# A change to a kernel

A Trainium2 kernel in raw Bass. Each change is traced through the code before it is run; then its result is given, and at the end why.

## The inputs

From the reference program:

~~~python
kernel_name = 'mk_adaln_d1_jaxref_r8_b6ec93'
~~~

The reference program's inputs, by name, type and shape:

~~~text
L0_attn_x: float32 [1, 2048, 128]
L0_attn_Wq: float32 [128, 1024]
L0_attn_bq: float32 [1024]
L0_attn_Wk: float32 [128, 256]
L0_attn_bk: float32 [256]
L0_attn_Wv: float32 [128, 256]
L0_attn_bv: float32 [256]
L0_attn_Wo: float32 [1024, 128]
L0_attn_bo: float32 [128]
L0_ffn_gate: float32 [128, 8]
L0_ffn_experts_w1: float32 [8, 128, 512]
L0_ffn_experts_w2: float32 [8, 512, 128]
L0_ffn_experts_w3: float32 [8, 128, 512]
L0_c: float32 [1, 128]
L0_wmod: float32 [128, 768]
~~~

## The kernel

This version passes the check below. Parts that the changes do not touch are left out, as marked.

~~~python
from contextlib import ExitStack
import numpy as np
import concourse.bass as bass
from concourse import mybir
ALU = mybir.AluOpType
ACT = mybir.ActivationFunctionType
AX = mybir.AxisListType
F32 = mybir.dt.float32
F32R = mybir.dt.float32r
BF16 = mybir.dt.bfloat16
P = 128
BANK = 512
HEAD = 64
HALF = HEAD // 2
# ... lines 15 to 18 left out
def rotary_tables(tokens):
    inv_freq = (1.0 / np.float32(ROPE_BASE) ** (np.arange(0, HEAD, 2, dtype=np.float32) / np.float32(HEAD)))
# ... lines 21 to 35 left out
def block_kernel(nc, x_in, Wq, bq, Wk, bk, Wv, bv, Wo, bo, gate, w1, w2, w3, c, wmod,
                 cos, sin, ident_in, causal_in, out):
    T, E = x_in.shape[1], x_in.shape[2]
    GROUPS = Wk.shape[1] // HEAD
    QH = Wq.shape[1] // HEAD // GROUPS
    PAIRS = QH // 2
    TILES = T // P
    QK = (QH + 1) * HEAD
    QKV = QK + HEAD
    NX, INNER = w1.shape[0], w1.shape[2]
    IT = INNER // P
    SLOT_TILES = 2 * TILES + NX
    SLOT_QUADS, Y_ROWS = 4, 16
    ROW = E + 4
    W_FIRST, W_STEP, FIRST, TOKEN = range(E, ROW)
    Y_SPACE = 3 * T + SLOT_TILES * P
    TB = BANK // P
    SCORE_BANKS, RING_BANKS, KEY_SLOTS = 2, 4, 5
    CHUNKS = TILES // TB
    LEAD = 2 * TB
    EARLY, EARLY_LOWS, LOW_ROWS = TILES - TB, 3, 9
    EARLY_SLOTS = (2 * EARLY * P - NX * (P - 1) + P - 1) // P // TB * TB
    SCALE = float(HEAD) ** -0.5
    assert E == P and SCALE == 0.125 and QH == 4
    PAIR_STEPS = range(CHUNKS * PAIRS)
    N_J = CHUNKS * PAIRS
# ... lines 62 to 68 stand in the diff
            return x[1]
        return {"pv": 2.1, "qmax": 1.5, "proj": 3.0, "low": 3.0, "qk": 3.5, "poolsum": 0.01, "maxed": 0.25,
# ... lines 71 to 81 stand in the diff
                ("low", i + 2), ("low", i + 3)]
    def turned(ch):
        return [("qk", ch * TB + t) for t in range(TB)]
    def tail_steps(J):
        steps = [("sum", J, m, piece) for m in range(2) for piece in range(3)]
        steps += [("rowsum", J), ("norm", J)]
        return steps + ([("out", J // PAIRS)] if J % PAIRS == PAIRS - 1 else [])
    def diag_steps(J):
        if J // PAIRS == CHUNKS - 1:
            return [("diagsum", J, m, part) for m in range(2) for part in range(2)]
        return [("poolsum", J, m, J // PAIRS) for m in range(2)]
    main = []
    starts, pending = [], []
    for J in PAIR_STEPS:
        starts.append(len(main))
        for q in range(J // PAIRS + 1):
            for r in range(TB):
                main += [("s", J, q, r, 0), ("s", J, q, r, 1)]
                if q < J // PAIRS and r % 2 == 0:
# ... lines 101 to 104 left out
                if r == (1 if q < J // PAIRS else 0) and q > 1:
                    if q < CHUNKS - 1:
                        main += [("poolsum", J, m, q - 1) for m in range(2)]
                    else:
                        main += [("quadsum", J, m, q - 1, part) for m in range(2) for part in range(TB)]
                pending.append(("pv", J, q, r))
    starts.append(len(main))
    before = np.cumsum([0.0] + [weight(x) for x in main])
    begin = [float(before[k]) for k in starts]
    begin += [begin[-1] + x for x in begin[1:3]]
    paired = [k for k in range(1, len(main)) if main[k][0] == main[k - 1][0] == "pv"]
    for k in paired:
        before[k] = before[k - 1]
    def place(items, lo, hi):
        at = [begin[int(x)] + (x % 1) * (begin[int(x) + 1] - begin[int(x)]) for x in (lo, hi)]
        ends = np.cumsum([weight(x) for x in items])
        return [(at[0] + (at[1] - at[0]) * float(end - weight(x) / 2) / float(ends[-1]), x)
                for x, end in zip(items, ends)]
    def merge(*placed):
# ... lines 124 to 131 stand in the diff
        place(max_steps(6), 4.89, 5.72), place(max_steps(7), 5.77, 6.8),
        place(diag_steps(6) + tail_steps(6), 7.0, 7.48),
    ] + [place([("qmax", J, 1)], J - 0.03, J - 0.02) for J in range(2, N_J)]\
      + [place(diag_steps(J), J + 1.02, J + 1.1) for J in range(5)]\
      + [place(tail_steps(J), J + 1.36, J + 2.02) for J in range(5)]
# ... lines 137 to 143 stand in the diff
        place(diag_steps(7), 8.03, 8.4), place(tail_steps(7), 8.45, 9.3),
    ]
    last_pair = [
        place(diag_steps(5), 6.03, 6.06), place(tail_steps(5), 6.08, 6.36),
        place([("ln_stats", 0)], 6.4, 6.41), place([("ln_dev", 0)], 6.5, 6.51), place([("ln_scale", 0)], 6.52, 6.53),
        place([("ln_turn", r) for r in range(CHUNKS - 1)], 6.62, 6.68),
        place([("router", 0)], 6.72, 6.73), place([("route_exp", 0)], 6.8, 6.81), place([("count", 0)], 6.82, 6.83),
        place([("send", t) for t in range(EARLY)], 6.85, 7.6),
        place([("weights", e) for e in range(EARLY_LOWS)], 7.55, 7.7),
        [(begin[end] + 1e-3, ("rowpart", end - 1, k)) for k in range(TB)],
        [(begin[end] + 2e-3, ("rowpart", end - 1, TB + k)) for k in range(TB)],
        [(begin[end] + 3e-3, x) for x in (("rowsum", end - 1), ("norm", end - 1))],
    ]
    def sums_of_last(order):
        kept = []
        for p, x in order:
            if x[0] in ("poolsum", "quadsum") and x[1] == end - 1:
                continue
            kept.append((p, x))
            if x[0] == "pv" and x[1] == end - 1 and x[2] in (1, 2):
                kept += [(p, ("quadsum", end - 1, m, x[2], x[3])) for m in range(2)]
        return kept
    def group_order(*more):
        return [y for items in ([(float(b), x) for b, x in zip(before, main) if x[0] != "gap"], [(begin[end], x) for x in pending],
                                *side, *more) for y in items]
    def of_group(order, g):
        per_group = {"proj": TILES, "low": TILES, "qk": TILES, "out": CHUNKS}
        alone = ("modulation", "norm_x", "turn_x", "ln_stats", "ln_scale", "ln_dev", "ln_turn", "router", "route_exp", "count", "send",
                 "weights")
        return [x if x[0] in alone else (x[0], x[1] + g * per_group.get(x[0], N_J)) + x[2:] for x in order]
    lead_in = []
    maxima_first = max_steps(end) + [("qmax", end, 1)] + max_steps(end + 1) + [("qmax", end + 1, 1)]
# ... lines 176 to 188 left out
    for g in range(GROUPS):
        order = group_order(*next_group) if g < GROUPS - 1 else sums_of_last(group_order(*last_pair))
        at = [(p + g * begin[end], x) for (p, _), x in zip(order, of_group([x for _, x in order], g))]
        placed.append(at)
    steps += merge(*placed)
    class Counts:
        def __init__(self, order):
            self.order = order
            self.at = {}
            number = {}
            for x in order:
                self.at[x] = number.setdefault(x[0], 0)
                number[x[0]] += 1
            self.number = number
            self.slot_at, self.engine_of = {}, []
# ... lines 204 to 210 stand in the diff
                    self.engine_of.append(engine)
            self.vector_links = sum((x[0] == "maxed" and x[1] % N_J >= PAIRS)
                                    + (x[0] == "sum" and x[1] % N_J not in range(PAIRS) and x[3] == 1)
                                    + 2 * (x[0] == "rowsum")
                                    for x in order)
        def emptied(self, key):
            n = self.slot_at[key]
            return self.engine_of[n], self.engine_of[:n + 1].count(self.engine_of[n])
    def local(J):
        return J % N_J // PAIRS
    QUADS = 7
    quad_of, quad_owner = {}, []
    for x in steps:
        if x[0] == "s" and x[3] == 0:
            _, J, q, _, m = x
# ... lines 226 to 230 left out
    with ExitStack() as ctx:
        def sb(name, shape, dt=F32):
            return ctx.enter_context(nc.sbuf_tensor(name, shape, dt))
        def sem(name):
            return ctx.enter_context(nc.semaphore(name))
        PS = ctx.enter_context(nc.psum_tensor("PS", [P, 8, BANK], F32))
        SCORES, RING, AV = 0, 2, 6
        ident = sb("ident", [P, P])
        ident16 = sb("ident16", [P, P], BF16)
        causal16 = sb("causal16", [P, 2, P], BF16)
        lower = sb("lower", [P, TILES * (P + HALF + HEAD) + 2 * GROUPS * QKV + 6 * QK])
# ... lines 242 to 249 left out
        cos_sb, sin_sb = in_lower(TILES, HALF), in_lower(TILES, HEAD)
        qkv_sb, rotated = in_lower(2, QK), in_lower(2, QK)
# ... lines 252 to 254 left out
        wo_sb = sb("wo_sb", [P, GROUPS, PAIRS, E])
        c_sb = sb("c_sb", [P, 1])
        ones = sb("ones", [P, HEAD])
        gate_sb = sb("gate_sb", [P, NX])
        modcol = sb("modcol", [P, 4])
        gates = sb("gates", [P, 2, E])
        XA = sb("XA", [P, TILES, E])
        stats = sb("stats", [P, TILES, 6])
        moments = sb("moments", [P, TILES, 2])
        rstd = sb("rstd", [P, TILES])
        QT_W, QMT_W, KT_W = 2 * QH * BANK, QH * BANK, 2 * KEY_SLOTS * BANK
        QMAX_W, QS_W, KS_W = 2 * TB * QH * P, TB * QH * 2 * HEAD, TB * 2 * P
        store = sb("store", [P, KS_W + QMAX_W + QS_W + QT_W + QMT_W + KT_W], F32R)
        area = {}
        at = 0
        for name, words in (("k_split", KS_W), ("q_max", QMAX_W), ("q_split", QS_W), ("QT", QT_W), ("QMT", QMT_W),
                            ("KT", KT_W)):
            area[name] = store[:, at:at + words]
            at += words
        QT = area["QT"].rearrange("p (c h n) -> p c h n", c=2, h=QH)
        QMT = area["QMT"].rearrange("p (h n) -> p h n", h=QH)
        KT = area["KT"].rearrange("p (a n) -> p a n", a=2)
# ... lines 277 to 289 stand in the diff
        attnT = sb("attnT", [P, PAIRS, BANK])
        full = sb("full", [P, QUADS, TB, BANK])
        diag = sb("diag", [P, 2, TB, BANK])
        X = full[:, 0].rearrange("p a b -> p (a b)").rearrange("p (i e) -> p i e", e=E)
        flat = full[:, :].rearrange("p q a b -> p (q a b)")
        normed = flat[:, 3 * TB * BANK:4 * TB * BANK].rearrange("p (i e) -> p i e", e=E)
        wmod_sb = full[:, 1].rearrange("p a b -> p (a b)")[:, 0:6 * E]
        causal = full[:, 2, 0, 0:2 * P].rearrange("p (a b) -> p a b", b=P)
        silu_c, bo_sb, gate_bo = (full[:, 2, 1, n * P:(n + 1) * P] for n in range(3))
        gate_abs, gate_sign = (full[:, 2, 2, n * 2 * E:(n + 1) * 2 * E].rearrange("p (a b) -> p a b", b=E)
                               for n in range(2))
        BLANK_QUAD = 4
        blank = flat[:, BLANK_QUAD * TB * BANK:BLANK_QUAD * TB * BANK + SLOT_TILES * ROW].rearrange("p (k e) -> p k e", e=ROW)
        h_parts = store[:, 0:4 * BANK].rearrange("p (b a n) -> p b a n", b=2, a=2)
        parts_of = store[:, 4 * BANK:4 * BANK + NX * 4 * INNER].rearrange("p (x w a n) -> p x w a n", x=NX, w=2, a=2)
        free_at, free_to = [0], 5 * TB * BANK
# ... lines 306 to 342 left out
        place_of, second = small(2, EARLY), small(EARLY)
# ... lines 344 to 350 left out
        TABLES = [tables_of(lower[:, beats_at:hT_early_at]), tables_of(in_full(EARLY * NX * NX))]
# ... lines 352 to 355 left out
        load_of, full_tiles, until, limit, first, jump, left, spill, until_late = (small(NX) for _ in range(9))
        past, after_all = small(SLOT_TILES - EARLY_SLOTS), small(SLOT_TILES - EARLY_SLOTS)
        mask16 = sb("mask16", [P, EARLY, NX], BF16)
        slot_of = sb("slot_of", [P, 2, TILES], mybir.dt.uint32)
        expert_of = sb("expert_of", [P, SLOT_TILES], mybir.dt.int32)
        back_to = sb("back_to", [P, SLOT_TILES], mybir.dt.uint32)
# ... lines 362 to 373 left out
        ring_filled, ring_act, ring_dve, vector_chain = (
            sem("ring_filled"), sem("ring_act"), sem("ring_dve"), sem("vector_chain"))
# ... lines 376 to 397 left out
        back_ready, ld_y = sem("back_ready"), [sem("ld_y%d" % k) for k in range(CHUNKS)]
# ... lines 399 to 402 left out
        PROJECTIONS = ((Wq, bq, slice(0, QH * HEAD)), (Wk, bk, slice(QH * HEAD, QK)), (Wv, bv, slice(QK, QKV)))
        ring_sem = {"act": ring_act, "dve": ring_dve}
        n = Counts(steps)
        TURN_BANK, LATE_BANK = AV, AV + 1
        assert LAST % 2 == 1
# ... lines 408 to 410 left out
        def row_of(t):
            return [rows[:, t - tiles[0], :] for _, parts in BATCH for tiles, rows in parts if t in tiles][0]
# ... lines 413 to 424 left out
        def _(sp):
            def load_x(tiles, landed):
                sp.dma_start(X[:, tiles], x_in[0].rearrange("(i p) e -> p i e", p=P)[:, tiles]).then_inc(landed, 16)
            load_x(slice(0, LEAD), ld_x[0])
            sp.dma_start(wmod_sb[:], wmod).then_inc(ld_mod, 16)
            load_x(slice(LEAD, TILES), ld_x[1])
# ... lines 431 to 433 left out
            sp.dma_start(wo_sb[:], Wo.rearrange("(g j p) e -> p g j e", p=P, j=PAIRS))\
              .then_inc(ld_const, 16)
            for w, b, at in PROJECTIONS:
                width = at.stop - at.start
                sp.dma_start(wqkv[:, 1:GROUPS, at], w.rearrange("e (g n) -> e g n", g=GROUPS)[:, 1:GROUPS]).then_inc(ld_attn, 16)
                sp.dma_start(bqkv[:, 1:GROUPS, at], b[width:GROUPS * width].rearrange("(g n) -> g n", n=width)
                             .partition_broadcast(P)).then_inc(ld_attn, 16)
            sp.dma_start(cos_sb[:, LEAD:TILES], cos.rearrange("p (i d) -> p i d", d=HALF)[:, LEAD:TILES]).then_inc(ld_attn, 16)
            sp.dma_start(sin_sb[:, LEAD:TILES], sin.rearrange("p (i d) -> p i d", d=HEAD)[:, LEAD:TILES]).then_inc(ld_attn, 16)
# ... lines 443 to 466 left out
            sp.wait_ge(ring_filled, n.slot_at["rowsum", LAST - 1] + 1)
            sp.wait_ge(quad_added, n.at["quadsum", LAST, 1, 1, TB - 1] + 1)
# ... lines 469 to 471 left out
            sp.wait_ge(ring_filled, n.slot_at["rowsum", LAST] + 1)
# ... lines 473 to 483 left out
            for ch in range(CHUNKS):
                for choice in range(2):
                    first = (choice * TILES + ch * TB) * P
                    sp.dma_start(returned[:, choice, ch * TB:(ch + 1) * TB],
                                 made.ap()[first:first + TB * P].rearrange("(i p) e -> p i e", p=P)).then_inc(ld_y[ch], 16)
            for ch in range(CHUNKS):
# ... lines 490 to 492 left out
            sp.wait_ge(stored, CHUNKS * 16)
        @block.gpsimd
        def _(pool):
# ... lines 496 to 500 left out
            nc.gpsimd.memset(k_split[:, :, 1, HEAD:HEAD + 1].bitcast(F32), 1.0)
            nc.gpsimd.memset(k_split[:, :, 1, HEAD + 1:P].bitcast(F32), 0.0)
            nc.gpsimd.memset(q_max[:, :, :, :, HEAD + 1:P].bitcast(F32), 0.0)
# ... lines 504 to 513 left out
            def walk():
                for x in n.order:
# ... lines 516 to 519 left out
                    elif x[0] == "poolsum":
                        _, J, m, q = x
# ... lines 522 to 543 left out
            def rotary(x):
# ... lines 545 to 551 left out
                qk = qkv_sb[:, i % 2, :].rearrange("p (h n) -> p h n", n=HEAD)
                rc = rot_cos[:].rearrange("p (h n) -> p h n", n=HEAD)
                rs = rot_sin[:].rearrange("p (h n) -> p h n", n=HEAD)
                ro = rotated[:, i % 2].rearrange("p (h n) -> p h n", n=HEAD)
                halves = 2 * (QH + 1)
# ... lines 557 to 559 left out
                for lo, hi in ((0, HALF), (HALF, HEAD)):
                    sn = sin_sb[:, i:i + 1, lo:hi].broadcast_to([P, QH + 1, HALF])
                    done = link(nc.gpsimd.tensor_tensor(rs[:, :, lo:hi], qk[:, :, HALF - lo:HEAD - lo], sn, ALU.mult))
# ... lines 563 to 575 left out
            for e in POOL_LOWS:
                pool.wait_ge(w_rounded, e + 1)
                nc.gpsimd.tensor_tensor(parts_of[:, e, :, 1, :], raw[:, e], parts_of[:, e, :, 0, :].bitcast(F32),
                                        ALU.subtract).then_inc(low_pool, 1)
            def split_rows(q):
                width = len(quad_tiles(q)) * P
                pool.wait_ge(x_rounded, q + 1)
                nc.gpsimd.tensor_tensor(h_parts[:, q % 2, 1, 0:width], hT_full[:, q % 2, 0:width],
                                        h_parts[:, q % 2, 0, 0:width].bitcast(F32), ALU.subtract).then_inc(x_split, 1)
# ... lines 585 to 601 left out
        def _(act):
            act.dma_start(c_sb[:], c.rearrange("a e -> e a")).then_inc(ld_c, 16)
            act.dma_start(ident[:], ident_in).then_inc(ld_ident, 16)
            for w, b, at in PROJECTIONS:
                width = at.stop - at.start
                act.dma_start(wqkv[:, 0, at], w[:, 0:width]).then_inc(ld_first, 16)
                act.dma_start(bqkv[:, 0, at], b[0:width].partition_broadcast(P)).then_inc(ld_first, 16)
            act.dma_start(cos_sb[:, 0:LEAD], cos.rearrange("p (i d) -> p i d", d=HALF)[:, 0:LEAD]).then_inc(ld_first, 16)
            act.dma_start(sin_sb[:, 0:LEAD], sin.rearrange("p (i d) -> p i d", d=HEAD)[:, 0:LEAD]).then_inc(ld_first, 16)
# ... lines 611 to 614 left out
            def deviation_of_x(batch):
                t = slice(batch * LEAD, (batch + 1) * LEAD)
# ... lines 617 to 638 left out
            def weights_rounded(e):
                act.wait_ge(ld_w13[e], 32)
                if e == 0:
                    act.wait_ge(ring_filled, n.slot_at["qmax", LAST, 1] + 1)
                nc.scalar.copy(parts_of[:, e, :, 0, :], raw[:, e]).then_inc(w_rounded, 1)
            def ring_to(dst, key, width, shape=None):
                slot = n.slot_at[key]
                act.wait_ge(ring_filled, slot + 1)
                src = PS[:, RING + slot % RING_BANKS, 0:width]
# ... lines 648 to 650 left out
            def exps(x):
                _, J, q, r, m = x
                ch = local(J)
                bank = SCORES + n.at[x] % SCORE_BANKS
                if q < ch:
                    k = quad_of[J, m, q]
                    if r == 0 and k >= QUADS:
                        oJ, om, oq = quad_owner[k - QUADS]
                        if oq >= local(oJ) - 1:
                            act.wait_ge(ring_filled, n.slot_at["rowsum", oJ] + 1)
# ... lines 661 to 667 left out
                    act.wait_ge(scores_ready, n.at[x] + 1)
                    nc.scalar.activation(full[:, k % QUADS, r, :], PS[:, bank, :], ACT.Exp).then_inc(probs_ready, 1)
                else:
                    if r == 0 and J > 0:
                        act.wait_ge(pv_done, n.at["pv", J - 1, local(J - 1), TB - 1] + 1)
                        if ("poolsum", J - 1, m, local(J - 1)) in n.at:
                            act.wait_ge(pool_added, n.at["poolsum", J - 1, m, local(J - 1)] + 1)
                        else:
                            act.wait_ge(diag_added, n.at["diagsum", J - 1, m, 1] // 2 + 1)
                    act.wait_ge(scores_ready, n.at[x] + 1)
                    nc.scalar.activation(diag[:, m, r, r * P:BANK], PS[:, bank, r * P:BANK], ACT.Exp)\
                      .then_inc(probs_ready, 1)
            def round_parts(x):
                b, ch = x[1] % TB, x[1] // TB
                act.wait_ge(rotated_ready, n.at[x] + 1)
                if ("k", x[1] - TB) in n.slot_at:
# ... lines 684 to 690 stand in the diff
                for x in n.order:
                    if x[0] == "low":
                        round_parts(x)
                    elif x[0] == "turn_x":
                        modulated_x(x[1])
                    elif x[0] == "qk":
                        i = x[1] % TILES
                        ch, t = divmod(i, TB)
                        ring_to(QT[:, ch % 2, :, t * P:(t + 1) * P], ("q",) + x[1:], QH * P, QH)
                        ring_to(KT[:, :, key_at(x[1]):key_at(x[1]) + P], ("k",) + x[1:], 2 * P, 2)
                    elif x[0] == "qmax":
                        ring_to(QMT[:, 2 * (x[1] % PAIRS) + x[2], :], x, BANK)
                    elif x[0] == "s":
                        exps(x)
                    elif x[0] == "ln_dev":
                        deviation(0)
                    elif x[0] == "ln_turn":
                        act.wait_ge(ring_filled, n.slot_at[x] + 1)
# ... lines 709 to 715 left out
            def turned_rows(q):
                width = len(quad_tiles(q)) * P
# ... lines 718 to 721 left out
                nc.scalar.activation(hT_full[:, q % 2, 0:width], PS[:, TURN_BANK, 0:width], ACT.Identity,
                                     bias=modcol[:, 2:3], scale=modcol[:, 3:4]).then_inc(x_scaled, 1)
                nc.scalar.activation(h_parts[:, q % 2, 0, 0:width], PS[:, TURN_BANK, 0:width], ACT.Identity,
# ... lines 725 to 728 left out
            def hidden_out(k):
# ... lines 730 to 732 left out
                nc.scalar.copy(hidden_T[:, k % 2].rearrange("p t n -> p (t n)"), PS[:, 4, :]).then_inc(hidden_copied, 1)
# ... lines 734 to 750 left out
        def _(dve):
# ... lines 752 to 763 left out
            def variance(tiles):
                t = slice(tiles[0], tiles[-1] + 1)
                nc.vector.tensor_scalar(moments[:, t, 1], moments[:, t, 1], LN_EPS, None, ALU.add)\
                  .then_inc(var_ready, 1)
            def normalise(source, to, tiles, part):
                t = slice(tiles[0], tiles[-1] + 1)
                dve.wait_ge(std_ready, part)
                link(nc.vector.reciprocal(rstd[:, t], rstd[:, t]))
                for i in tiles:
                    last = nc.vector.tensor_scalar(to(i)[:, 0:E], source[:, i, :], moments[:, i, 0:1],
                                                   rstd[:, i:i + 1], ALU.subtract, ALU.mult)
                    if i % TB == TB - 1:
                        last.then_inc(norm_ready, 1)
            def modulation(part):
                if part == 0:
                    dve.wait_ge(ld_const, 48)
                    dve.wait_ge(ld_attn, 128)
                    scale_queries(slice(1, GROUPS))
# ... lines 782 to 793 left out
                elif part == 1:
                    nc.vector.tensor_tensor(XA[:], X[:], gate_bo[:].unsqueeze(1).broadcast_to([P, TILES, E]), ALU.add)
                else:
                    for g in range(GROUPS):
                        last = nc.vector.tensor_tensor(wo_sb[:, g], wo_sb[:, g],
                                                       gates[:, 0:1, :].broadcast_to([P, PAIRS, E]), ALU.mult)
                    last.then_inc(mod_ready, 1)
            def scale_queries(groups):
                for t in (wqkv, bqkv):
                    q_cols = t[:, groups, 0:QH * HEAD]
# ... lines 804 to 806 left out
            tile_stats(X, range(LEAD))
# ... lines 808 to 811 left out
            normalise(X, lambda i: normed[:, i, :], range(LEAD), 1)
            dve.wait_ge(ld_first, 128)
            scale_queries(slice(0, 1))
            dve.wait_ge(ld_x[1], 16)
            tile_stats(X, range(LEAD, TILES))
# ... lines 817 to 819 left out
            nc.vector.tensor_copy(ident16[:], ident[:])
            nc.vector.tensor_copy(causal16[:], causal[:]).then_inc(masks_ready, 1)
# ... lines 822 to 827 left out
            def step(x):
                def ring_wait(key):
                    dve.wait_ge(ring_filled, n.slot_at[key] + 1)
                    return RING + n.slot_at[key] % RING_BANKS
                kind = x[0]
                if kind == "norm_x":
                    normalise(X, lambda i: normed[:, i, :], range(LEAD, TILES), 2)
                elif kind == "modulation":
                    modulation(x[1])
                elif kind == "ln_stats":
                    dve.wait_ge(ring_dve, n.emptied(("out", GROUPS * CHUNKS - 2))[1])
                    tile_stats(XA, range(EARLY))
                    variance(range(EARLY))
                    dve.wait_ge(pv_done, n.at["pv", LAST - N_J, CHUNKS - 1, TB - 1] + 1)
                    dve.wait_ge(ring_filled, n.slot_at["k", GROUPS * TILES - 1] + 1)
# ... lines 843 to 845 left out
                elif kind == "router":
                    bank = ring_wait(x)
                    ranks(0, PS[:, bank, 0:EARLY * NX], ring_dve)
                elif kind == "count":
                    weights(0)
                    bank = ring_wait(x)
                    early_places(PS[:, bank])
                elif kind == "weights":
                    weights_low(x[1])
                elif kind == "proj":
                    g, i = divmod(x[1], TILES)
                    bank = ring_wait(x)
                    if n.at[x] >= 2:
                        dve.wait_ge(rotated_ready, n.at[x] - 1)
                    nc.vector.tensor_tensor(qkv_sb[:, i % 2, :], PS[:, bank, 0:QK],
                                            bqkv[:, g, 0:QK], ALU.add)\
                      .then_inc(proj_added, 1)
                    nc.vector.tensor_tensor(V[:, values(x[1]), :], PS[:, bank, QK:QKV], bqkv[:, g, QK:QKV], ALU.add)\
                      .then_inc(ring_dve, 1)
# ... lines 865 to 892 stand in the diff
                    dve.wait_ge(pv_done, n.at["pv", J, q, k] + 1)
                    if q > 1:
                        if ("poolsum", J, m, q - 1) in n.at:
                            dve.wait_ge(pool_added, n.at["poolsum", J, m, q - 1] + 1)
                        else:
                            dve.wait_ge(quad_added, n.at["quadsum", J, m, q - 1, k] + 1)
                    a, b = quad_of[J, m, q] % QUADS, quad_of[J, m, q - 1] % QUADS
                    nc.vector.tensor_tensor(full[:, a, k], full[:, a, k], full[:, b, k], ALU.add).then_inc(quad_added, 1)
                elif kind == "diagsum":
                    _, J, m, part = x
                    ch = local(J)
                    acc = full[:, acc_quad(J, m)]
                    if part == 0:
                        dve.wait_ge(probs_ready, n.at["s", J, ch, TB - 1, m] + 1)
                        dve.wait_ge(quad_added, n.at["quadsum", J, m, ch - 1, TB - 1] + 1)
                    for r in ((0, 3), (1, 2))[part]:
# ... lines 909 to 912 left out
                elif kind == "sum":
                    _, J, m, piece = x
# ... lines 915 to 931 left out
                elif kind == "rowsum":
                    J = x[1]
                    bank = ring_wait(x)
                    nc.vector.transpose(sum_cols[:], PS[:, bank, :]).then_inc(ring_dve, 1)
                    dve.wait_ge(ring_dve, n.emptied(x)[1])
# ... lines 937 to 939 left out
                elif kind == "norm":
                    J = x[1]
                    dve.wait_ge(pv_done, n.at["pv", J, local(J), TB - 1] + 1)
                    nc.vector.tensor_tensor(attnT[:, J % PAIRS, :], PS[:, AV + J % 2, :], inv_rows[:], ALU.mult)\
                      .then_inc(attn_ready, 1)
                elif kind == "out":
                    bank = ring_wait(x)
                    ch = x[1]
                    i = ch % CHUNKS * TB
                    rows = XA[:, i:i + TB, :].rearrange("p a b -> p (a b)")
                    nc.vector.tensor_tensor(rows, rows, PS[:, bank, :], ALU.add).then_inc(ring_dve, 1)
            dve.wait_ge(pads_ready, 1)
            def weights_low(e):
                dve.wait_ge(w_rounded, e + 1)
                nc.vector.tensor_tensor(parts_of[:, e, :, 1, :], raw[:, e], parts_of[:, e, :, 0, :].bitcast(F32),
                                        ALU.subtract).then_inc(low_dve, 1)
            def tables():
# ... lines 957 to 960 left out
                nc.vector.scalar_tensor_tensor(out=earlier16, in0=causal16[:, 1, :], scalar=0.0, in1=ident16[:],
                                               op0=ALU.is_ge, op1=ALU.subtract)
                nc.vector.tensor_scalar(ones16, causal16[:, 0, :], 0.0, 1.0, ALU.mult, ALU.add).then_inc(masks16_ready, 1)
            def per_expert(t, n_tiles):
                return t.unsqueeze(1).broadcast_to([P, n_tiles, NX])
            def ranks(batch, logits_ps, taken):
# ... lines 967 to 969 left out
                link(nc.vector.reduce_max(best[:, 0:nt], logits_ps.rearrange("p (t x) -> p t x", x=NX), AX.X))
# ... lines 971 to 978 left out
                nc.vector.tensor_tensor(lg, lg, best[:, 0:nt].unsqueeze(2).broadcast_to([P, nt, NX]),
                                        ALU.subtract).then_inc(logits_ready, 1)
                link(nc.vector.tensor_reduce(rank[:, 0:nt].rearrange("p t x -> p (t x)"),
                                             bt.rearrange("p t a b -> p (t a) b"), AX.X, ALU.add))
                nc.vector.tensor_scalar(mask16[:, 0:nt], rank[:, 0:nt], 1.5, None, ALU.is_lt).then_inc(chosen, 1)
            def weights(batch):
                tiles, row_parts = BATCH[batch]
                nt, picked = len(tiles), TABLES[batch][6]
                rk, tw, ts, sec = rank[:, 0:nt], tok_w[:, 0:nt], tok_sum[:, 0:nt], second[:, 0:nt]
# ... lines 988 to 991 left out
                nc.vector.reduce_sum(ts, tw, AX.X)
# ... lines 993 to 996 left out
                for part, rows in row_parts:
                    at = slice(part[0] - tiles[0], part[-1] + 1 - tiles[0])
                    nc.vector.reduce_sum(rows[:, :, FIRST], picked[:, 1, at], AX.X)
                link(nc.vector.reduce_sum(best[:, 0:nt], picked[:, 0, 0:nt], AX.X))
                nc.vector.scalar_tensor_tensor(out=sec, in0=best[:, 0:nt], scalar=-2.0, in1=ts, op0=ALU.mult, op1=ALU.add)
                link(nc.vector.reciprocal(ts, ts))
                for part, rows in row_parts:
                    at = slice(part[0] - tiles[0], part[-1] + 1 - tiles[0])
# ... lines 1005 to 1007 left out
            def place_rows(batch, counts):
# ... lines 1009 to 1014 left out
                link(nc.vector.tensor_tensor(pl, c3, per_expert(first, nt), ALU.add))
# ... lines 1016 to 1020 left out
                link(nc.vector.reduce_sum(place_of[:, :, 0:nt], picked[:, :, 0:nt], AX.X))
                nc.vector.tensor_copy(slot_of[:, :, tiles[0]:tiles[-1] + 1], place_of[:, :, 0:nt]).then_inc(slots_ready, 1)
            def up_to(batch, t, to):
                below = TABLES[batch][3]
                link(nc.vector.tensor_tensor(below, upto, t.unsqueeze(1).broadcast_to([P, NX, NX]), ALU.mult))
                link(nc.vector.reduce_sum(to, below, AX.X))
            def owners(batch, tiles, bounds, to):
# ... lines 1028 to 1032 left out
                link(nc.vector.reduce_sum(to, of, AX.X))
            def early_places(bank):
                half, over = EARLY * NX, TABLES[0][1]
                link(nc.vector.tensor_reduce(load_of, bank[:, half:2 * half].rearrange("p (t x) -> p x t", x=NX), AX.X, ALU.add))
# ... lines 1037 to 1040 left out
                link(nc.vector.reduce_sum(full_tiles, over, AX.X))
                up_to(0, full_tiles, until)
                nc.vector.tensor_scalar(limit, full_tiles, float(P), None, ALU.mult)
                nc.vector.tensor_tensor(first, until, full_tiles, ALU.subtract)
                link(nc.vector.scalar_tensor_tensor(out=spill, in0=numbers[:, 0:NX], scalar=until[:, NX - 1:NX], in1=until,
                                                    op0=ALU.add, op1=ALU.subtract))
                nc.vector.tensor_scalar(jump, spill, float(P), None, ALU.mult)
                nc.vector.tensor_tensor(left, load_of, limit, ALU.subtract)
                link(nc.vector.tensor_scalar(first, first, float(P), None, ALU.mult))
                place_rows(0, bank[:, 0:half])
                dve.sem_inc(ring_dve, 1)
                owners(0, range(EARLY_SLOTS), until, owner_of[:, 0:EARLY_SLOTS])
                nc.vector.tensor_copy(expert_of[:, 0:EARLY_SLOTS], owner_of[:, 0:EARLY_SLOTS]).then_inc(owners_ready, 1)
            def late_tables(bank):
                half, over = TB * NX, TABLES[1][1]
                link(nc.vector.tensor_reduce(load_of, bank[:, half:2 * half].rearrange("p (t x) -> p x t", x=NX), AX.X, ALU.add))
# ... lines 1057 to 1061 left out
                link(nc.vector.reduce_sum(spill, over[:, :, 0:NX], AX.X))
                up_to(1, spill, until_late)
                nc.vector.tensor_scalar(limit, left, -1.0, float(P), ALU.mult, ALU.add)
                nc.vector.tensor_scalar(first, numbers[:, 0:NX], until[:, NX - 1:NX], float(P), ALU.add, ALU.mult)
                link(nc.vector.tensor_tensor(jump, until_late, spill, ALU.subtract))
                nc.vector.tensor_tensor(first, first, left, ALU.add)
                link(nc.vector.tensor_tensor(jump, jump, numbers[:, 0:NX], ALU.subtract))
                link(nc.vector.tensor_scalar(jump, jump, float(NX - 1), float(P), ALU.add, ALU.mult))
            def late_owners():
# ... lines 1071 to 1073 left out
                nc.vector.tensor_scalar(past, numbers[:, EARLY_SLOTS:SLOT_TILES], total, None, ALU.subtract)
# ... lines 1075 to 1087 left out
            for x in n.order:
                if x[0] == "rowpart":
# ... lines 1090 to 1093 left out
            def addresses(q):
                dve.wait_ge(fetched[q % SLOT_QUADS], (q // SLOT_QUADS + 1) * 16)
                tiles = slice(quad_tiles(q)[0], quad_tiles(q)[-1] + 1)
# ... lines 1097 to 1149 left out
            for ch in range(CHUNKS):
# ... lines 1151 to 1155 left out
        def _(pe):
# ... lines 1157 to 1182 left out
            def step(x):
                def ring_bank(key):
                    k = n.slot_at[key]
                    if k >= RING_BANKS:
                        engine = n.engine_of[k - RING_BANKS]
                        need(ring_sem[engine], n.engine_of[:k - RING_BANKS + 1].count(engine))
                    return RING + k % RING_BANKS
# ... lines 1190 to 1196 left out
                elif kind == "proj":
                    need(hT_ready, x[1] % TILES // TB + 1)
                    need(q_scaled, 1 + (x[1] >= TILES))
                    nc.tensor.matmul(PS[:, ring_bank(x), 0:QKV], hT[:, x[1] % TILES, :],
                                     wqkv[:, x[1] // TILES, :], start=True, stop=True).then_inc(ring_filled, 1)
                elif kind == "qk":
                    i = x[1]
                    need(low_ready, n.at["low", i] + 1)
                    bank = ring_bank(("q", i))
                    for h in range(QH):
                        last = nc.tensor.transpose(PS[:, bank, h * P:(h + 1) * P],
                                                   q_split[:, i % TB, h].rearrange("p a b -> p (a b)").bitcast(F32),
                                                   ident[:])
                    last.then_inc(ring_filled, 1)
                    bank = ring_bank(("k", i))
                    for m in range(2):
                        last = nc.tensor.transpose(PS[:, bank, m * P:(m + 1) * P], k_split[:, i % TB, m].bitcast(F32),
# ... lines 1214 to 1233 stand in the diff
                    if ("low", J // PAIRS * TB + TB - 1) in n.at:
                        need(q_max_ready, n.at["low", J // PAIRS * TB + TB - 1] + 1)
                    bank = ring_bank(x)
                    for t in range(TB):
                        last = nc.tensor.transpose(PS[:, bank, t * P:(t + 1) * P],
                                                   q_max[:, J // PAIRS % 2, t, 2 * (J % PAIRS) + m, :].bitcast(F32),
                                                   ident[:])
                    last.then_inc(ring_filled, 1)
                elif kind == "s":
                    _, J, q, r, m = x
                    ch, h, k = local(J), 2 * (J % PAIRS) + m, n.at[x]
                    need(hT_ready, CHUNKS)
                    taken(("k", J // PAIRS * TB + TB - 1))
                    taken(("qmax", J, m))
                    if k >= SCORE_BANKS:
                        need(probs_ready, k - SCORE_BANKS + 1)
                    keys = key_at(J // N_J * TILES + q * TB + r)
# ... lines 1251 to 1253 left out
                    nc.tensor.matmul(o, KT[:, 0, keys:keys + P], QT[:, ch % 2, h, q0:BANK],
                                     start=True, stop=False)
                    last = nc.tensor.matmul(o, KT[:, 1, keys:keys + P], QMT[:, h, q0:BANK],
                                            start=False, stop=q < ch)
                    if q == ch:
                        last = nc.tensor.matmul(PS[:, bank, q0:q0 + P], ident16[:], causal16[:, 1, :],
                                                start=False, stop=True)
                    last.then_inc(scores_ready, 1)
                elif kind == "pv":
                    _, J, q, r = x
# ... lines 1264 to 1269 left out
                    for m in range(2):
                        pT = full[:, quad_of[J, m, q] % QUADS, r, :] if q < ch else diag[:, m, r, q0:BANK]
                        last = nc.tensor.matmul(PS[HEAD * m:HEAD * (m + 1), AV + J % 2, q0:BANK],
                                                V[:, values(J // N_J * TILES + kt), :],
                                                pT, start=(kt == 0), stop=(kt == ch * TB + TB - 1))
                    last.then_inc(pv_done, 1)
                elif kind == "rowpart":
                    J, k = x[1:]
                    bank = ring_bank(("rowsum", J)) if k == 0 else RING + n.slot_at["rowsum", J] % RING_BANKS
                    if k < TB:
                        need(quad_added, max(n.at["quadsum", J, m, CHUNKS - 2, k] for m in range(2)) + 1)
                    r = k - TB
                    for m in range(2):
                        piece = full[:, acc_quad(J, m), k, :] if k < TB else diag[:, m, r, r * P:BANK]
                        last = nc.tensor.matmul(PS[HEAD * m:HEAD * (m + 1), bank, BANK - piece.shape[-1]:BANK], ones[:], piece,
                                                start=k == 0, stop=k == 2 * TB - 1)
                    if k == 2 * TB - 1:
                        last.then_inc(ring_filled, 1)
                elif kind == "rowsum" and x[1] == LAST:
                    pass
                elif kind == "rowsum":
                    J = x[1]
                    need(sum_ready, 2 * n.at[x] + 2)
                    bank = ring_bank(x)
                    for m in range(2):
                        acc = full[:, acc_quad(J, m), 0, :]
                        last = nc.tensor.matmul(PS[HEAD * m:HEAD * (m + 1), bank, :], ones[:], acc,
                                                start=True, stop=True)
                    last.then_inc(ring_filled, 1)
                elif kind == "ln_turn":
                    need(norm_ready, CHUNKS + x[1] + 1)
                    bank = ring_bank(x)
                    for t in range(TB):
                        last = nc.tensor.transpose(PS[:, bank, t * P:(t + 1) * P], row_of(x[1] * TB + t)[:, 0:E], ident[:])
                    last.then_inc(ring_filled, 1)
                elif kind == "router":
                    taken(("ln_turn", CHUNKS - 2))
                    bank = ring_bank(x)
# ... lines 1308 to 1310 left out
                    last.then_inc(ring_filled, 1)
                elif kind == "count":
                    need(masks16_ready, 1)
                    need(chosen, 1)
                    count(PS[:, ring_bank(x)], EARLY).then_inc(ring_filled, 1)
                elif kind == "out":
                    ch = x[1]
                    need(attn_ready, n.at["norm", PAIRS * ch + PAIRS - 1] + 1)
                    bank = ring_bank(x)
                    for t in range(TB):
                        for j in range(PAIRS):
                            last = nc.tensor.matmul(PS[:, bank, t * P:(t + 1) * P], attnT[:, j, t * P:(t + 1) * P],
                                                    wo_sb[:, ch // CHUNKS, j, :],
                                                    start=(j == 0), stop=(j == PAIRS - 1))
                    last.then_inc(ring_filled, 1)
# ... lines 1326 to 1377 left out
            def late(k):
                bank = PS[:, LATE_BANK]
                if k == LATE_OUT:
                    pe.wait_ge(attn_ready, n.at["norm", LAST] + 1)
                    for t in range(TB):
                        for j in range(PAIRS):
                            last = nc.tensor.matmul(bank[:, t * P:(t + 1) * P], attnT[:, j, t * P:(t + 1) * P],
                                                    wo_sb[:, GROUPS - 1, j, :], start=(j == 0), stop=(j == PAIRS - 1))
                elif k == LATE_TURN:
                    pe.wait_ge(norm_ready, 2 * CHUNKS)
# ... lines 1388 to 1390 left out
                elif k == LATE_ROUTER:
                    pe.wait_ge(hT_ready, CHUNKS + 1)
# ... lines 1393 to 1400 left out
            for x in n.order:
                if x == ("rowpart", LAST, 0):
                    pe.wait_ge(attn_ready, n.at["norm", LAST - 1] + 1)
# ... lines 1404 to 1410 left out
            pe.wait_ge(ring_dve, n.engine_of.count("dve"))
# ... lines 1412 to 1448 left out
~~~

## The check

Each version is built for the chip and then run in the instruction-level simulator with its race detector on. The run must end, and the outputs must be finite and agree with the reference within bounds. A version can fail by a data race, a semaphore race, a deadlock, NaN or inf, wrong values, a read of memory that it has not written, or a refusal by the build. The simulator fills memory that was never written with NaN and refuses most reads of bytes that still belong to an earlier tile.

## Change 1, to the kernel above

~~~diff
--- before.py
+++ after.py
@@ -62,7 +62,7 @@
     LAST = GROUPS * N_J - 1
     def weight(x):
         if x[0] in ("s", "max"):
-            _, J, m, t, b = x if x[0] == "max" else (x[0], x[1], x[4], x[3], x[2])
+            _, J, t, b = x if x[0] == "max" else (x[0], x[1], x[3], x[2])
             part = 1.0 if b < J % N_J // PAIRS else ((t + 1) if x[0] == "max" else (TB - t)) / TB
             return part * (3.78 if x[0] == "max" else 2.0)
         if x[0] == "gap":
@@ -71,11 +71,10 @@
                 "diagsum": 3.3, "quadsum": 0.01, "sum": 2.8, "rowsum": 12.6, "norm": 2.8, "modulation": 0.0,
                 "out": 8.0, "ln_stats": 1.0, "ln_scale": 1.0, "ln_turn": 2.0, "ln_dev": 0.01, "router": 4.0, "route_exp": 0.01, "count": 4.0, "rowpart": 0.01, "send": 1.0,
                 "weights": 1.0}[x[0]]
-    def maxima(J, m):
-        return [("max", J, m, t, b) for t in range(TB) for b in range(J % N_J // PAIRS + 1)] + [("maxed", J, m)]
+    def maxima(J):
+        return [("max", J, t, b) for t in range(TB) for b in range(J % N_J // PAIRS + 1)] + [("maxed", J, m) for m in range(2)]
     def max_steps(J):
-        first, second = maxima(J, 0), maxima(J, 1)
-        return first + second[:3] + [("qmax", J, 0)] + second[3:]
+        return maxima(J) + [("qmax", J, 0)]
     def parts(ch):
         i = ch * TB
         return [("proj", i), ("proj", i + 1), ("low", i), ("proj", i + 2), ("low", i + 1), ("proj", i + 3),
@@ -124,8 +123,7 @@
         return [x for _, x in sorted((y for items in placed for y in items), key=lambda y: y[0])]
     end = N_J
     side = [
-        place(maxima(2, 0), 0.5, 1.25),
-        place([("qmax", 2, 0)] + maxima(2, 1), 1.27, 1.8),
+        place(max_steps(2), 0.5, 1.8),
         place(parts(2), 0.6, 2.59), place(turned(2), 2.59, 3.05), place(parts(3), 3.23, 4.08),
         place(turned(3), 3.84, 4.87),
         place(max_steps(3), 2.01, 2.95), place(max_steps(4), 2.82, 3.88), place(max_steps(5), 4.02, 4.88),
@@ -137,7 +135,7 @@
     next_group = [
         place(diag_steps(5), 6.05, 6.1), place(tail_steps(5), 6.22, 6.84),
         place(parts(CHUNKS), 5.1, 6.0), place(turned(CHUNKS), 6.1, 6.3), place(parts(CHUNKS + 1), 7.0, 7.8),
-        place(maxima(end, 0) + maxima(end, 1), 6.85, 7.4), place(maxima(end + 1, 0) + maxima(end + 1, 1), 7.4, 7.9),
+        place(maxima(end), 6.85, 7.4), place(maxima(end + 1), 7.4, 7.9),
         place([("qmax", end, m) for m in range(2)], 7.9, 7.97),
         place([("qmax", end + 1, m) for m in range(2)], 8.02, 8.3),
         place(turned(CHUNKS + 1), 8.05, 8.5),
@@ -204,7 +202,7 @@
             for x in order:
                 for key, engine in {
                     "proj": [(x, "dve")], "qk": [(("q",) + x[1:], "act"), (("k",) + x[1:], "act")],
-                    "max": [(x, "dve")], "qmax": [(x, "act")], "rowsum": [(x, "dve")] if x[1] < LAST else [], "rowpart": [(("rowsum", x[1]), "dve")] if x[0] == "rowpart" and x[2] == 0 else [],
+                    "max": [(("max", x[1], m) + x[2:], "dve") for m in range(2)], "qmax": [(x, "act")], "rowsum": [(x, "dve")] if x[1] < LAST else [], "rowpart": [(("rowsum", x[1]), "dve")] if x[0] == "rowpart" and x[2] == 0 else [],
                     "out": [(x, "dve")], "ln_turn": [(x, "act")], "router": [(x, "dve")], "count": [(x, "dve")],
                 }.get(x[0], []):
                     self.slot_at[key] = len(self.engine_of)
@@ -277,13 +275,19 @@
         q_max = area["q_max"].rearrange("p (c t h n) -> p c t h n", c=2, t=TB, h=QH)
         q_split = area["q_split"].rearrange("p (t h a n) -> p t h a n", t=TB, h=QH, a=2)
         k_split = area["k_split"].rearrange("p (t a n) -> p t a n", t=TB, a=2)
+        def by_pairs(heads):
+            return heads.rearrange("p (j m) n -> p j m n", m=2)
+        def high_parts(b):
+            return q_split[:, b].rearrange("p (j m) a n -> p j (m a) n", m=2)[:, :, 0:4:3, :]
+        def low_parts(b):
+            return q_split[:, b].rearrange("p (j m) a n -> p j (m a) n", m=2)[:, :, 1:3, :]
         def key_at(tile):
             return tile // TB % KEY_SLOTS * BANK + tile % TB * P
         V = sb("V", [P, TILES + 2 * TB, HEAD])
         def values(i):
             g, t = divmod(i, TILES)
             return t + TILES if t < 2 * TB and g % 2 else t
-        part_max = sb("part_max", [P, TB, CHUNKS])
+        part_max = sb("part_max", [P, 2, TB, CHUNKS])
         sum_cols = sb("sum_cols", [P, BANK])
         inv_cols = sb("inv_cols", [P, BANK // 32])
         inv_rows = sb("inv_rows", [P, BANK])
@@ -684,7 +688,7 @@
                     act.wait_ge(ring_filled, n.slot_at["k", x[1] - TB] + 1)
                 q = rotated[:, b % 2, 0:QH * HEAD].rearrange("p (h n) -> p h n", n=HEAD)
                 k = rotated[:, b % 2, QH * HEAD:QK].unsqueeze(1).broadcast_to([P, 2, HEAD])
-                nc.scalar.copy(q_split[:, b, :, 0, :], q)
+                nc.scalar.copy(high_parts(b), by_pairs(q))
                 nc.scalar.copy(k_split[:, b, 0, :].rearrange("p (a n) -> p a n", a=2), k).then_inc(parts_ready, 1)
                 nc.scalar.copy(q_max[:, ch % 2, b, :, 0:HEAD], q).then_inc(q_max_ready, 1)
             def walk():
@@ -865,28 +869,29 @@
                 elif kind == "low":
                     b = x[1] % TB
                     dve.wait_ge(parts_ready, n.at[x] + 1)
-                    nc.vector.tensor_tensor(q_split[:, b, :, 1, :],
-                                            rotated[:, b % 2, 0:QH * HEAD].rearrange("p (h n) -> p h n", n=HEAD),
-                                            q_split[:, b, :, 0, :].bitcast(F32), ALU.subtract)
+                    nc.vector.tensor_tensor(low_parts(b),
+                                            by_pairs(rotated[:, b % 2, 0:QH * HEAD].rearrange("p (h n) -> p h n", n=HEAD)),
+                                            high_parts(b).bitcast(F32), ALU.subtract)
                     nc.vector.tensor_tensor(k_split[:, b, 1, 0:HEAD], rotated[:, b % 2, QH * HEAD:QK],
                                             k_split[:, b, 0, 0:HEAD].bitcast(F32), ALU.subtract).then_inc(low_ready, 1)
                 elif kind == "max":
-                    _, J, m, t, b = x
+                    _, J, t, b = x
                     ch = J % N_J // PAIRS
-                    bank = ring_wait(x)
                     width = BANK if b < ch else (t + 1) * P
-                    if ch == 0:
-                        nc.vector.tensor_reduce(q_max[:, 0, t, 2 * (J % PAIRS) + m, HEAD:HEAD + 1],
-                                                PS[:, bank, 0:width], AX.X, ALU.max, negate=True).then_inc(ring_dve, 1)
-                    else:
-                        nc.vector.reduce_max(part_max[:, t, b:b + 1], PS[:, bank, 0:width], AX.X).then_inc(ring_dve, 1)
+                    for m in range(2):
+                        scores = PS[:, ring_wait(("max", J, m, t, b)), 0:width]
+                        if ch == 0:
+                            nc.vector.tensor_reduce(q_max[:, 0, t, 2 * (J % PAIRS) + m, HEAD:HEAD + 1],
+                                                    scores, AX.X, ALU.max, negate=True).then_inc(ring_dve, 1)
+                        else:
+                            nc.vector.reduce_max(part_max[:, m, t, b:b + 1], scores, AX.X).then_inc(ring_dve, 1)
                 elif kind == "maxed":
                     _, J, m = x
                     ch = J % N_J // PAIRS
                     dve.wait_ge(ring_dve, n.emptied(("max", J, m, TB - 1, ch))[1])
                     if ch:
                         vlink(nc.vector.tensor_reduce(q_max[:, ch % 2, :, 2 * (J % PAIRS) + m, HEAD],
-                                                      part_max[:, :, 0:ch + 1], AX.X, ALU.max, negate=True))
+                                                      part_max[:, m, :, 0:ch + 1], AX.X, ALU.max, negate=True))
                     dve.sem_inc(max_ready, 1)
                 elif kind == "quadsum":
                     _, J, m, q, k = x
@@ -1214,20 +1219,23 @@
                                                    ident[:])
                     last.then_inc(ring_filled, 1)
                 elif kind == "max":
-                    _, J, m, t, b = x
+                    _, J, t, b = x
                     need(masks_ready, 1)
                     taken(("k", J // PAIRS * TB + t))
-                    ch, h = J % N_J // PAIRS, 2 * (J % PAIRS) + m
-                    bank = ring_bank(x)
+                    ch, h = J % N_J // PAIRS, 2 * (J % PAIRS)
+                    banks = [ring_bank(("max", J, m, t, b)) for m in range(2)]
                     last_bank = b == ch
                     w = (t + 1) * P if last_bank else BANK
                     keys = key_at(J // N_J * TILES + b * TB)
-                    last = nc.tensor.matmul(PS[:, bank, 0:w], QT[:, ch % 2, h, t * P:(t + 1) * P],
-                                            KT[:, 0, keys:keys + w], start=True, stop=not last_bank)
+                    for m in range(2):
+                        half = slice(HEAD * m, HEAD * (m + 1))
+                        last = nc.tensor.matmul(PS[:, banks[m], 0:w], QT[half, ch % 2, h + m, t * P:(t + 1) * P],
+                                                KT[half, 0, keys:keys + w], start=True, stop=not last_bank)
                     if last_bank:
-                        last = nc.tensor.matmul(PS[:, bank, w - P:w], ident16[:], causal16[:, 0, :],
-                                                start=False, stop=True)
-                    last.then_inc(ring_filled, 1)
+                        for bank in banks:
+                            last = nc.tensor.matmul(PS[:, bank, w - P:w], ident16[:], causal16[:, 0, :],
+                                                    start=False, stop=True)
+                    last.then_inc(ring_filled, 2)
                 elif kind == "qmax":
                     _, J, m = x
                     need(max_ready, n.at["maxed", J, m] + 1)
~~~

### Trace

1. Inventory, in diff order.
- `weight`: the `max` tuple loses `m`. `("max", J, t, b)` still weighs up to 3.78, but now covers two heads.
- `maxima`/`max_steps`: one `max` list, two `maxed`, then `qmax(J,0)`. `side` and `next_group` placements follow.
- `Counts`: each `max` step takes two ring slots, keys `("max", J, m, t, b)`, both "dve".
- `high_parts`, `low_parts`: new views of `q_split`; `by_pairs` groups the heads of `rotated` to match. `part_max` gains a head dim.
- ACT `round_parts` and DVE `low`: write through the new views.
- DVE `max`/`maxed`: loop over `m`, `part_max[:, m]`.
- PE `max`: two 64-row matmuls into two banks, the causal matmuls, and `then_inc(ring_filled, 2)`.

2. The views. `q_split[:, b]` is [P, 4, 2, 64]; grouping (m a) gives index 2m+a, stride 64. `[0:4:3]` picks 0 and 3: head m=0 at a=0, head m=1 at a=1. `[1:3]` picks 1 (m=0, a=1) and 2 (m=1, a=0). The two views are disjoint and together cover all four blocks, so the transpose of `(a b)` reads nothing unwritten. `by_pairs(q)` is [P, 2, 2, 64] and matches. Each pattern has partition plus three dims, and starts are 4-byte aligned. DVE computes q minus `high_parts` per (j, m), the right pairing.

3. QT after transposition. Even heads hold high in rows 0..63 and low in 64..127; odd heads hold the reverse. Does score step `s` suffer? It multiplies by `KT[:, 0]`, made from `k_split[:, b, 0]`, where `k` is broadcast to both halves. So khi·(qhi+qlo) holds in either order. The second product uses `KT[:, 1]` (k low, then 1, then 0) with `QMT`, from `q_max`, whose copy into `[..., 0:HEAD]` is unchanged. Scores keep their values.

4. The maxima matmul. m=0: `half` = 0:64, even head, high rows. m=1: 64:128, odd head, high rows. Both meet khi. The result is qhi·khi rather than q·khi. It serves only as a per-query shift: numerator (`pv`) and denominator (`rowsum`) come from the same exponentials, so a tiny shift error cancels.

5. Operand legality. Both operands start at partition 0 or both at 64, K=64, so row tiles (0,0) and (64,0) are valid start partitions. Output is 128 partitions, w ≤ 512 fp32, one bank. Could two row tiles hit one bank at once? `banks` come from consecutive slots modulo 4, say 2 and 3, always distinct. The following causal matmul covers all 128 rows into `banks[0]`. The Trainium skill's tensor engine page says matmuls start and complete in program order, and the PSUM page's collision case for two TensorE writes concerns different row tiles of one tiling mode. This full-height matmul overlaps the first tile's rows and is not such a pair. Between steps the banks differ, and reuse waits for DVE.

6. Written bits. Bank 0 gets `start=True`, then bank 1 gets `start=True` in its own bank, then `start=False` on w-P:w of each. A start clears only its own bank, so the causal block adds to both.

7. Semaphore arithmetic. Take a `max` at slots 10 and 11. `ring_bank` needs slots 6 and 7 emptied. Before it `ring_filled` is 10; afterwards 12. DVE waits for 11, then 12; both are met only by that increment. It sits on the last matmul, and order of completion covers both banks. Next key: slot 12, wait 13. DVE increments `ring_dve` once per head, m=0 then m=1, matching `engine_of`.
Is an increment of 2 allowed? The Trainium skill's overview says compute semaphores go by 1, with DMA at 16. The text reads as the unit contrasted with DMA; whether a builder rejects 2 is not shown. This stays a residual risk.

8. Ring deadlock. Slots k and k+1 need k-4 and k-3 emptied. Two slots of four, both from earlier steps of the common order, so no step waits on its own output. A first `max` with k<4 waits only where `k >= RING_BANKS`.

9. `maxed`. m=0 waits `emptied(("max", J, 0, 3, ch))`, m=1 the next count; every write of the relevant `part_max[:, m]` precedes it. The reduce reads [P, 4, ch+1], innermost over b, giving four values into `q_max[..., HEAD]`. `vector_links` counts the same number of `maxed` steps. `vlink`'s body is left out.

10. Order of steps after the weight change. Does `max(4, ...)` overtake `maxed(3, ...)`? `max_steps(3)` weighs 24.57+0.5+1.5 = 26.57 over 2.01..2.95, so `maxed(3,0)` sits near 2.884. `max_steps(4)` weighs 41.69 over 2.82..3.88, so `max(4,0,0)` sits near 2.868 (taking intervals 2 and 3 as equal, as both are chunk 1). It comes first and overwrites `part_max[:, m, 0, 0]` of J=3. What follows? For query tile 0 of J=3, the maximum over block 0 is replaced by that of another query's row. The writes are on one in-order engine and `maxed` waits on its own later count, so no race. The altered number is finite and only a shift; it cancels between `pv` and the row sum unless scores differ by tens, enough for `exp` to overflow or underflow. The old text had this overlap for m=1 too (2.845 against 2.948), which indicates the size of the shift is tolerable for that head; m=0 now joins it with scores of the same kind.

11. Prerequisites in order. `max(4,0,*)` takes `("k", 8)`, placed near 2.65. The t=1 trip begins near 3.08, after tile 9 at 2.76; tiles 10 and 11 are at 2.88 and 2.99. `max_steps(6)` starts at 4.89 after `turned(3)` ends at 4.87. `maxima(end)` at 6.85 follows `turned(CHUNKS)`, 6.3. In the second group, `max_steps(2)` starts at 8.5, after `turned(CHUNKS+1)`'s last tile near 8.44. `qmax(J,1)` at J-0.03 follows `maxed(J,1)`: 2.97 against 2.89, and 3.97 against 3.84.

12. `QMT` reuse. `qmax(4,0)` near 3.86 rewrites the slot read by J=2, whose `s` steps end at 3; ACT has already waited for `scores_ready` of those. `qmax(2,0)` lands near 1.76, after J=0.

13. `q_split` reuse. ACT rewrites b only after `ring_filled` for `("k", x[1]-TB)`, past the transposes, which came after `low_ready`. DVE's low waits `parts_ready`, on the ACT copy after the high copy; ACT is FIFO. `part_max` grows 64 bytes per partition.

14. Weighing. No race, cycle or unwritten read turns up. The riskiest new access is the 64-row pair feeding one increment of 2. It is closed by `last.then_inc(ring_filled, 2)` with in-order matmul completion and by `banks` reserving both slots. What remains is the builder's view of 2, and the shift overwritten in step 10. The forecast is a pass.

Verdict before the run: it passes the check (chance of passing: 82 in 100).

### Result

The version failed with a data race.

~~~text
RaceCondition: Single-core race (core 0)
READ(part_max) without proper synchronization with prior op WRITE(part_max) which is DVE instruction #183, but this READ is only synchronized with DVE instructions through #180.
Prior Instruction I-4517 : DVE TensorReduce wait:S[ring_filled]>=89 out=[dt.float32@part_max_set:[[32, 128], [1, 1]]] in=[dt.float32@PS_set+1024:[[4096, 128], [1, 512]]] op=AluOpType.max axis=AxisListType.X  update:S[ring_dve]++1
Current Instruction I-4521 : DVE TensorReduce wait:S[ring_dve]>=61 out=[dt.float32r@store_set+3392:[[18432, 128], [512, 4]]] in=[dt.float32@part_max_set:[[32, 128], [4, 4], [1, 2]]] op=AluOpType.max axis=AxisListType.X negate=True  update:S[vector_chain]++1
~~~

## Why change 1 failed

Another version passed the same check. Against the failing version:

~~~diff
--- before.py
+++ after.py
@@ -126,7 +126,7 @@
         place(max_steps(2), 0.5, 1.8),
         place(parts(2), 0.6, 2.59), place(turned(2), 2.59, 3.05), place(parts(3), 3.23, 4.08),
         place(turned(3), 3.84, 4.87),
-        place(max_steps(3), 2.01, 2.95), place(max_steps(4), 2.82, 3.88), place(max_steps(5), 4.02, 4.88),
+        place(max_steps(3), 2.01, 2.8), place(max_steps(4), 2.84, 3.88), place(max_steps(5), 4.02, 4.88),
         place(max_steps(6), 4.89, 5.72), place(max_steps(7), 5.77, 6.8),
         place(diag_steps(6) + tail_steps(6), 7.0, 7.48),
     ] + [place([("qmax", J, 1)], J - 0.03, J - 0.02) for J in range(2, N_J)]\
~~~

The message names the pair. `[4, 4], [1, 2]` and output offset 3392 (1024 + 2048 + 2·128 + 64) identify the read as `maxed(3, 0)`. I-4517, 512 wide, is by the placement arithmetic `max(4, 0, 0)`, head 0, writing `part_max[:, 0, 0, 0:1]`.

On the index scale, the last `max` of J=3 sits at 2.812, `max(4, 0, 0)` at 2.868 and `maxed(3, 0)` at 2.884. The read waits on `n.emptied(("max", J, m, TB - 1, ch))`, its own last maximum: `ring_dve` 61, DVE instructions through #180. The overwrite is #183. The checker's rule, from the message, is that program order on DVE does not synchronise a read after a write.

The repair ends `max_steps(3)` at 2.8 and starts `max_steps(4)` at 2.84, its first maximum near 2.887. Both `maxed` reads now precede the overwrite: a cure, which also restores J=3's own maximum.

Chip harm is unclear. The Vector page says a same-engine read after write needs a semaphore, but also that one intervening DVE op removed the stale read in its measurement; head 1's reduce stands between here. Either value is only a softmax shift, which cancels unless `exp` overflows or underflows (not run).

The trace in hindsight. Step 10 found the place, correctly at 2.868 against 2.884, then closed it with "The writes are on one in-order engine and `maxed` waits on its own later count, so no race". That count belongs to `max(3, 3, 1)`, near 2.812, so it is earlier than the overwrite. Placing that third item would have shown it, and the Vector page denies that DVE order makes a read after write safe.

Step 9 checked only J=3's writes to `part_max`, not J=4's.

Step 10's comparison with the old text missed its protection. There `max(4, 0, 0, 0)` and `max(4, 0, 0, 1)` stood near 2.845 and 2.894, before `max(3, 1, 3, 1)` at 2.911, so the `ring_dve` wait covered them. `max(4, 0, 0, 2)`, near 2.925, wrote column 2, outside the read `0:ch + 1`. The old values were shifted but ordered. Step 14's "No race" fell with this.

To carry over. When a change regroups steps whose placement windows overlap and share a scratch buffer, place three items: the next group's first write, the read, and the producer whose count the read waits for. A write between producer and read is not covered by that wait, even on the same Vector queue.
